# A change to a kernel

A Trainium2 kernel in raw Bass. Each change is traced through the code before it is run; then its result is given, and at the end why.

## The inputs

The reference program's inputs, by name, type and shape:

~~~text
L0_attn_a_x: float32 [8, 256, 128]
L0_attn_a_Wq: float32 [128, 128]
L0_attn_a_Wk: float32 [128, 128]
L0_attn_a_Wv: float32 [128, 128]
L0_attn_a_Wo: float32 [128, 128]
L0_attn_b_w_qkv: float32 [128, 3072]
L0_attn_b_w_out: float32 [1024, 128]
L0_ffn_gate_w: float32 [8, 128]
L0_ffn_gate_b: float32 [8]
L0_ffn_w1: float32 [8, 256, 128]
L0_ffn_b1: float32 [8, 256]
L0_ffn_w3: float32 [8, 256, 128]
L0_ffn_b3: float32 [8, 256]
L0_ffn_w2: float32 [8, 128, 128]
L0_ffn_b2: float32 [8, 128]
L0_ffn_sw1: float32 [256, 128]
L0_ffn_sb1: float32 [256]
L0_ffn_sw3: float32 [256, 128]
L0_ffn_sb3: float32 [256]
L0_ffn_sw2: float32 [128, 128]
L0_ffn_sb2: float32 [128]
L1_attn_a_W_Q: float32 [128, 128]
L1_attn_a_W_K: float32 [128, 128]
L1_attn_a_W_V: float32 [128, 128]
L1_attn_a_W_O: float32 [128, 128]
L1_attn_b_W_up: float32 [128, 256]
L1_attn_b_b_up: float32 [256]
L1_attn_b_conv_w: float32 [128, 3]
L1_attn_b_conv_b: float32 [128]
L1_attn_b_W_delta: float32 [128, 128]
L1_attn_b_b_delta: float32 [128]
L1_attn_b_W_B: float32 [128, 64]
L1_attn_b_b_B: float32 [64]
L1_attn_b_W_C: float32 [128, 64]
L1_attn_b_b_C: float32 [64]
L1_attn_b_A_log: float32 [128, 64]
L1_attn_b_D_skip: float32 [128]
L1_attn_b_W_down: float32 [128, 128]
L1_attn_b_b_down: float32 [128]
L1_ffn_gate_w: float32 [32, 128]
L1_ffn_w_gate_up: float32 [32, 128, 128]
L1_ffn_w_down: float32 [32, 64, 128]
L1_ffn_shared_w_gate_up: float32 [128, 128]
L1_ffn_shared_w_down: float32 [64, 128]
~~~

## The kernel

This version passes the check below. Parts that the changes do not touch are left out, as marked.

~~~python
from contextlib import ExitStack
import concourse.bass as bass
from concourse import mybir
LAYERS = 8
PASSES = 4
ALU = mybir.AluOpType
ACT = mybir.ActivationFunctionType
AX_X = mybir.AxisListType.X
F32 = mybir.dt.float32
BF16 = mybir.dt.bfloat16
F32R = mybir.dt.float32r
P = 128
T = 512
NT = T // P
L = 256
NB = T // L
H = 16
DA = 8
DB = 64
# ... lines 20 to 31 left out
def tables():
# ... lines 33 to 35 left out
    half = layout([("sel0", (E0 + 1) * P), ("sel1", (E1 // 2) * P), ("pick", 16 * P), ("lower", P), ("ones", P), ("hide", P),
# ... lines 37 to 53 left out
class Core:
    def __init__(self, nc, ctx, const_in, half_in, weights_in, up_in):
        self.nc, self.ctx = nc, ctx
        self.const_in, self.half_in, self.weights_in, self.up_in = const_in, half_in, weights_in, up_in
        self.const_at, self.half_at, self.group_at = tables()
        sb = self.sb
        self.const = sb("const", [P, self.const_at[1]])
        self.half = sb("half", [P, self.half_at[1]], BF16)
# ... lines 62 to 70 left out
        self.banks = ctx.enter_context(nc.psum_tensor("banks", [P, 8, 512], F32))
        self.bank = [self.banks[:, i, :] for i in range(8)]
        self.tokens = [ctx.enter_context(nc.semaphore(f"tokens{p}")) for p in range(PASSES)]
        self.half_loaded = ctx.enter_context(nc.semaphore("half_loaded"))
        self.loaded_first = ctx.enter_context(nc.semaphore("loaded_first"))
        self.loaded = ctx.enter_context(nc.semaphore("loaded"))
        self.w_loaded = [ctx.enter_context(nc.semaphore(f"w_loaded{g}")) for g in range(6)]
        self.up_loaded = [ctx.enter_context(nc.semaphore(f"up_loaded{n}")) for n in range(2)]
# ... lines 79 to 82 left out
    def sb(self, name, shape, dt=F32):
        return self.ctx.enter_context(self.nc.sbuf_tensor(name, shape, dt, side="left"))
    def hold_weights(self, ctx, groups):
        for g in groups:
            self.weights[g] = ctx.enter_context(
                self.nc.sbuf_tensor(f"weights{g}", [P, self.group_at[g][1]], F32, side="left"))
    def hold_up(self, ctx, n):
        width = self.up_at[n][1]
        self.up_high[n] = ctx.enter_context(self.nc.sbuf_tensor(f"up_high{n}", [P, width], F32R, side="left"))
        self.up_low[n] = ctx.enter_context(self.nc.sbuf_tensor(f"up_low{n}", [P, width], F32R, side="left"))
    def hold_whole(self, ctx, n, side):
        self.up_whole[n] = ctx.enter_context(
            self.nc.sbuf_tensor(f"up_whole{n}", [P, self.up_at[n][1]], F32, side=side))
    def room(self, number):
        home, side = ExitStack(), ("right", "left")[number % 2]
        def sb(name, shape, dt=F32):
            return home.enter_context(self.nc.sbuf_tensor(f"{name}_{number}", shape, dt, side=side))
        return home, sb
    def table(self, act, name):
        if self.table_set != name:
            act.preload_act_table_set(name)
            self.table_set = name
    def load_tables(self, sp):
        rest = self.const_at[0]["cosq"][0]
        sp.dma_start(self.weights[0][:], self.weights_in[0]).then_inc(self.w_loaded[0], 16)
        sp.dma_start(self.const[:, rest:], self.const_in[:, rest:]).then_inc(self.loaded, 16)
        sp.dma_start(self.up_whole[0][:], self.up_in[0]).then_inc(self.up_loaded[0], 16)
        sp.dma_start(self.half[:], self.half_in).then_inc(self.half_loaded, 16)
        for g in range(1, 6):
            sp.dma_start(self.weights[g][:], self.weights_in[g]).then_inc(self.w_loaded[g], 16)
    def c(self, name):
        at, width = self.const_at[0][name]
        return self.const[:, at:at + width]
# ... lines 116 to 124 left out
    def semaphores(self, layer, names):
        self.generations.pop(0).close()
        self.generations.append(self.ctx.enter_context(ExitStack()))
        self.opened += 1
        return {n: self.generations[-1].enter_context(self.nc.semaphore(f"{layer}{self.opened}_{n}")) for n in names}
    def zero_stale(self, engine, mine):
        if self.stale is not None and self.stale != mine:
            for nums in runs(sorted(s.num for s in self.stale.values())):
                engine.sem_clear(nums)
        self.stale = mine
# ... lines 135 to 142 left out
class Chain:
    def __init__(self, sem):
        self.sem, self.count = sem, 0
    def on(self, engine):
        def link(ins):
            self.count += 1
            ins.then_inc(self.sem, 1)
            engine.wait_ge(self.sem, self.count)
        return link
class Following:
    def __init__(self, piece, engine, nxt, host):
        self.piece, self.engine, self.done = piece, engine, 0
# ... lines 155 to 160 left out
    def rest(self):
        while self.done < self.count:
            self.piece(self.engine, 0, self.done)
            self.done += 1
class Stage:
    def __init__(self, s, home, pieces, within, tensor, scalar, gpsimd, vector, run, prepared=None, sync=None):
        self.s, self.home, self.pieces, self.within, self.run = s, home, pieces, within, run
# ... lines 168 to 171 left out
def keep_clock(k, pe, n, bank=5):
    for _ in range(n):
        pe.matmul(k.bank[bank][:], k.h("identb"), k.half[:, 0:512], start=True, stop=True)
def turn_in(k, x_in, nxt):
# ... lines 176 to 178 left out
    with ExitStack() as ctx:
        tok = ctx.enter_context(nc.sbuf_tensor("tok_in", [P, PASSES, NT, P], F32, side="left"))
        block = ctx.enter_context(nc.Block(no_gpsimd_drain=True))
        @block.sync
        def _(sp):
            k.zero_stale(sp, s)
            first = k.const_at[0]["cosq"][0]
            sp.dma_start(tok[:, 0], x_in[0].rearrange("(j p) d -> p j d", p=P)).then_inc(k.tokens[0], 16)
            sp.dma_start(k.const[:, 0:first], k.const_in[:, 0:first]).then_inc(k.loaded_first, 16)
            for p in range(1, PASSES):
                sp.dma_start(tok[:, p], x_in[p].rearrange("(j p) d -> p j d", p=P)).then_inc(k.tokens[p], 16)
            k.load_tables(sp)
        @block.tensor
        def _(pe):
            pe.wait_ge(k.loaded_first, 16)
            def turn(p):
                pe.wait_ge(k.tokens[p], 16)
                if p == 3:
                    pe.wait_ge(s["copied"], 1)
                for j in range(NT):
                    ins = pe.transpose(k.bank[BANKS[p]][:, j * P:(j + 1) * P], tok[:, p, j, :], k.c("ident"))
                ins.then_inc(s["turned"], 1)
            turn(0)
            pe.wait_ge(s["copied"], 1)
            nxt.tensor(pe, 0, 0)
            turn(1)
            nxt.tensor(pe, 0, 1)
            turn(2)
            turn(3)
            for n in range(2, nxt.pieces):
                nxt.tensor(pe, 0, n)
        @block.scalar
        def _(act):
            k.table(act, "natural_log_exp_and_others")
            for n in range(nxt.pieces):
                nxt.scalar(act, 0, n)
        @block.gpsimd
        def _(pool):
            for n in range(nxt.pieces):
                nxt.gpsimd(pool, 0, n)
        @block.vector
        def _(dve):
            dve.memset(k.base[:], 0.0)
            for p in range(PASSES):
                dve.wait_ge(s["turned"], p + 1)
# ... lines 224 to 253 stand in the diff
    pe.matmul(out, w_high, x_low, start=False, stop=False)
    return pe.matmul(out, w_low, x_high, start=False, stop=True)
PREP = ["n_cent", "n_sq", "n_copy", "n_var", "n_ln", "n_rstd", "n_out", "x_high", "x_low"]
def prepare_tensor(k, pe, s, p, n):
    if n == 0:
        pe.matmul(k.bank[7][:], k.c("centre"), k.x[:, p, :], start=True, stop=True).then_inc(s["n_cent"], 1)
# ... lines 260 to 263 left out
def prepare_scalar(k, act, s, p, n):
    if n == 0:
# ... lines 266 to 269 left out
        act.activation(k.xc[:], k.bank[7][:], ACT.Copy).then_inc(s["n_copy"], 1)
    if n == 1:
        act.wait_ge(s["n_var"], p + 1)
        k.table(act, "natural_log_exp_and_others")
        act.activation(k.sq[:], k.bank[7][:], ACT.Ln, bias=k.c("eps")).then_inc(s["n_ln"], 1)
        act.wait_ge(s["n_ln"], p + 1)
        act.activation(k.sq[:], k.sq[:], ACT.Exp, scale=-0.5).then_inc(s["n_rstd"], 1)
# ... lines 277 to 279 left out
def cut_scalar(k, act, s, p, x_high):
    act.wait_ge(s["n_out"], p + 1)
    act.activation(x_high[:, p % 2, :], k.xn[:, p % 2, :], ACT.Copy).then_inc(s["x_high"], 1)
# ... lines 283 to 286 left out
ROUTE = ["logits", "r_diff", "r_exp", "r_mask", "r_count", "r_split", "r_turned", "r_rows"]
def route_logits(k, pe, s, p, g, experts):
    pe.wait_ge(s["n_out"], p + 1)
    for j in range(NT):
        ins = pe.matmul(k.bank[7][:, j * experts:(j + 1) * experts], k.xn[:, p % 2, j * P:(j + 1) * P],
                        k.w(g, "gate"), start=True, stop=True)
    ins.then_inc(s["logits"], 1)
def route_counts(k, pe, s, p, experts, mask):
    pe.wait_ge(s["r_mask"], p + 1)
    for j in range(NT + 1):
        out = k.bank[7][:, j * experts:(j + 1) * experts]
        for i in range(min(j, NT)):
            ins = pe.matmul(out, k.h("ones"), mask[:, i, :], start=(i == 0), stop=(i == j - 1 and j == NT))
        if j < NT:
            ins = pe.matmul(out, k.h("lower"), mask[:, j, :], start=(j == 0), stop=True)
    ins.then_inc(s["r_count"], 1)
def route_turn(k, pe, s, p, split):
    pe.wait_ge(s["r_split"], p + 1)
    rows = split.shape[2]
    turned = k.bank[7][:].bitcast(BF16)
    for j in range(NT):
        ins = pe.transpose(turned[0:rows, j * P:(j + 1) * P], split[:, j, :], k.h("identb"))
    ins.then_inc(s["r_turned"], 1)
def route_exp(act, s, p, buf):
    act.wait_ge(s["r_diff"], p + 1)
    act.activation(buf["exp"][:], buf["diff"][:], ACT.Exp).then_inc(s["r_exp"], 1)
def route_vector(k, dve, s, link, buf, p, n, experts, choices, bias, seg, cap):
    E = experts
    logits = k.bank[7][:, 0:NT * E].rearrange("p (j e) -> p j e", e=E)
# ... lines 316 to 319 left out
    cw = buf["cw"][:, :, 0:E]
# ... lines 321 to 361 left out
        link(dve.tensor_copy(part(0), buf["cw"][:]))
# ... lines 363 to 366 left out
    if n == 5:
        dve.wait_ge(s["r_turned"], p + 1)
        rows = 3 * W
        dve.tensor_copy(buf["rows"][0:rows, p % 2, :], k.bank[7][:].bitcast(BF16)[0:rows, 0:T]) \
            .then_inc(s["r_rows"], 1)
def route_buffers(sb, experts, width, base):
    full = [P, NT, experts]
    buf = {n: sb("r_" + n, full) for n in ("diff", "exp", "score", "over", "equal", "rank")}
    buf["best"] = sb("r_best", [P, NT, 8])
    buf["top"], buf["sum"] = sb("r_top", [P, NT]), sb("r_sum", [P, NT])
    buf["cw"], buf["rest"] = sb("r_cw", [P, NT, width]), sb("r_rest", [P, NT, width])
    buf["split"] = sb("r_split", [P, NT, 3 * width], BF16)
    buf["rows"] = sb("r_rows", [P, 2, T], BF16)
# ... lines 380 to 382 left out
def linear_attention(k, number):
    nc = k.nc
    G, N = 0, DA
# ... lines 386 to 388 left out
    s = k.semaphores("lin", ["q", "k", "links", "q_low", "k_low", "feat", "ksum", "prod", "den", "floor", "inv", "qn",
                             "v", "kv", "state", "weighted", "y", "done", "keep", "up_high", "up_low"] + PREP)
    w = lambda name: k.w(G, name)
    links = Chain(s["links"])
    home, sb = k.room(number)
    q, qn, kk = sb("lin_q", [P, T]), sb("lin_qn", [P, 2, T]), sb("lin_k", [P, 2, T])
    q_low, k_low = sb("lin_q_low", [P, T]), sb("lin_k_low", [P, T])
    ksum, prod, inv = sb("lin_ksum", [P, T]), sb("lin_prod", [P, T]), sb("lin_inv", [P, T])
    def tensor(pe, p, n):
# ... lines 398 to 413 left out
        if n == 5:
# ... lines 415 to 417 left out
            if p >= 1:
                pe.wait_ge(s["floor"], p)
            pe.matmul(k.bank[5][:], k.c("heads"), prod[:], start=True, stop=True).then_inc(s["den"], 1)
    def scalar(act, p, n):
        link = links.on(act)
        if n == 0:
            if p == 0:
                act.wait_ge(k.loaded_first, 16)
            prepare_scalar(k, act, s, p, 0)
        if n == 1:
            prepare_scalar(k, act, s, p, 1)
        if n == 2:
            if p >= 1:
                act.wait_ge(s["feat"], 2 * p)
            act.wait_ge(s["q"], p + 1)
            link(act.activation(q_low[:], k.bank[3][:], ACT.Relu, scale=-1.0))
            act.activation(q_low[:], q_low[:], ACT.Exp, scale=-1.0).then_inc(s["q_low"], 1)
# ... lines 435 to 440 stand in the diff
        if n == 4:
            pool.wait_ge(s["ksum"], p + 1)
            pool.tensor_tensor(prod[:], ksum[:], q[:], ALU.mult).then_inc(s["prod"], 1)
        if n == 6:
            pool.wait_ge(s["inv"], p + 1)
            pool.tensor_tensor(qn[:, p % 2, :], q[:], inv[:], ALU.mult).then_inc(s["qn"], 1)
    def vector(dve, p, n):
        if n == 3:
# ... lines 449 to 453 left out
            if p >= 1:
                dve.wait_ge(s["qn"], p)
            dve.scalar_tensor_tensor(q[:], k.bank[3][:], 0.0, q_low[:], ALU.max, ALU.add).then_inc(s["feat"], 1)
            dve.wait_ge(s["k_low"], p + 1)
            dve.scalar_tensor_tensor(kk[:, p % 2, :], k.bank[4][:], 0.0, k_low[:], ALU.max, ALU.add) \
                .then_inc(s["feat"], 1)
        if n == 4:
            dve.wait_ge(s["feat"], 2 * p + 2)
            dve.tensor_tensor_scan(ksum[:], k.bank[2][:], kk[:, p % 2, :], 0.0, ALU.mult, ALU.add) \
# ... lines 463 to 471 stand in the diff
        with nc.Block(no_gpsimd_drain=True) as block:
            programs(nxt, block, kv, state, weighted)
    def programs(nxt, block, kv, state, weighted):
        @block.sync
        def _(sp):
            k.zero_stale(sp, s)
        @block.tensor
        def _(pe):
# ... lines 480 to 493 left out
            def project(g):
                p, e = g // N, g % N
                pe.wait_ge(s["weighted"], g + 1)
                if e == 0 and p >= 1:
                    pe.wait_ge(s["done"], p)
# ... lines 499 to 505 left out
                    value(g + 2)
                ahead(g // N + 1, g % N)
                if g >= 1:
                    project(g - 1)
            project(ALL - 1)
            follow.rest()
# ... lines 512 to 523 stand in the diff
            follow = Following(nxt.gpsimd, pool, nxt, "lin")
            gpsimd(pool, 0, 6)
            for g in range(ALL):
                p, e = g // N, g % N
                pool.wait_ge(s["state"], g + 1)
                if e == 0:
                    pool.wait_ge(s["qn"], p + 1)
                if g >= 2:
                    pool.wait_ge(s["y"], g - 1)
                pool.tensor_tensor(weighted[:, g % 2, :], state[:, g % 2, :], qn[:, p % 2, :], ALU.mult) \
# ... lines 534 to 545 left out
        def _(dve):
            follow = Following(nxt.vector, dve, nxt, "lin")
            def residual(p):
                dve.wait_ge(s["y"], N * (p + 1))
                dve.tensor_tensor(k.x[:, p, :], k.x[:, p, :], k.bank[6][:], ALU.add).then_inc(s["done"], 1)
# ... lines 551 to 569 left out
    return Stage(s, home, 5, {}, tensor, scalar, gpsimd, vector, run)
def biased_ffn(k, number):
    nc = k.nc
    G, N, W = 1, E0 + 1, E0 + 1
    CW = (4, 6)
    ALL = PASSES * N
    s = k.semaphores("ffn0", ["dve", "h", "cw", "h1", "h3", "gate", "linear", "tanh", "act", "down",
                              "cw_turned", "cw_rows", "summed", "done"] + PREP + ROUTE)
    w = lambda name: k.w(G, name)
    links = Chain(s["dve"])
    home, sb = k.room(number)
# ... lines 581 to 583 left out
    def tensor(pe, p, n):
# ... lines 585 to 598 left out
        if n == 8:
            pe.wait_ge(s["r_rows"], p + 1)
# ... lines 601 to 603 left out
    def scalar(act, p, n):
        if n == 0:
            prepare_scalar(k, act, s, p, 0)
        if n == 2:
            prepare_scalar(k, act, s, p, 1)
        if n == 3:
            cut_scalar(k, act, s, p, x_high)
        if n == 5:
            route_exp(act, s, p, buf)
        if n == 8:
            act.wait_ge(s["cw_turned"], p + 1)
            act.activation(cwr[0:W, p % 2, :], k.bank[7][0:W, :], ACT.Copy).then_inc(s["cw_rows"], 1)
# ... lines 616 to 619 left out
        link = links.on(dve)
# ... lines 621 to 630 left out
    def run(nxt):
        s1 = [sb(f"ffn0_s1{c}", [P, 2, T]) for c in "gl"]
        hg, hl = sb("ffn0_hg", [P, 2, T]), sb("ffn0_hl", [P, 2, T])
        th = sb("ffn0_th", [P, 2, T])
        p1 = sb("ffn0_p1", [P, T])
        a = sb("ffn0_a", [P, 2, T])
        with nc.Block(no_gpsimd_drain=True) as block:
            programs(nxt, block, s1, hg, hl, th, p1, a)
    def programs(nxt, block, s1, hg, hl, th, p1, a):
        @block.sync
        def _(sp):
            k.zero_stale(sp, s)
        @block.tensor
        def _(pe):
# ... lines 645 to 661 left out
            def spread_weights(g):
                p, e = g // N, g % N
                if e == 0:
                    pe.wait_ge(s["r_rows"], p + 1)
                if g >= 2:
                    pe.wait_ge(s["act"], g - 1)
                pe.matmul(k.bank[CW[g % 2]][:], k.h("sel0")[0:3 * W, e * P:(e + 1) * P], buf["rows"][0:3 * W, p % 2, :],
                          start=True, stop=True).then_inc(s["cw"], 1)
            def down(g):
                p, e = g // N, g % N
                pe.wait_ge(s["act"], g + 1)
                if e == 0 and p >= 1:
                    pe.wait_ge(s["done"], p)
                pe.matmul(k.bank[5][:], w(f"w2{e}"), a[:, g % 2, :], start=(e == 0), stop=False) \
                    .then_inc(s["down"], 1)
# ... lines 677 to 694 left out
        def _(act):
# ... lines 696 to 707 left out
            for g in range(ALL):
# ... lines 709 to 714 left out
                act.activation(th[:, g % 2, :], hg[:, g % 2, :], ACT.Tanh, scale=ALPHA / 2).then_inc(s["tanh"], 1)
# ... lines 716 to 723 left out
        def _(pool):
            follow = Following(nxt.gpsimd, pool, nxt, "ffn0")
            for g in range(ALL):
                pool.wait_ge(s["h3"], 2 * g + 1)
                pool.tensor_scalar(hg[:, g % 2, :], hg[:, g % 2, :], LIMIT, -BIG, ALU.min, ALU.max) \
                    .then_inc(s["gate"], 1)
                pool.wait_ge(s["h3"], 2 * g + 2)
                pool.tensor_scalar(hl[:, g % 2, :], hl[:, g % 2, :], LIMIT, -LIMIT, ALU.min, ALU.max) \
                    .then_inc(s["linear"], 1)
                if g // N + 1 < PASSES:
                    gpsimd(pool, g // N + 1, g % N)
                else:
                    follow.slot(g % N)
            follow.rest()
        @block.vector
        def _(dve):
# ... lines 740 to 748 left out
            def residual(p):
                dve.wait_ge(s["summed"], p + 1)
                dve.tensor_tensor(k.x[:, p, :], k.x[:, p, :], k.bank[5][:], ALU.add).then_inc(s["done"], 1)
            hidden(0)
            hidden(1)
            for g in range(ALL):
                dve.wait_ge(s["tanh"], g + 1)
# ... lines 756 to 760 left out
                dve.wait_ge(s["cw"], g + 1)
                if g >= 2:
                    dve.wait_ge(s["down"], g - 1)
                dve.tensor_tensor(a[:, g % 2, :], p1[:], k.bank[CW[g % 2]][:], ALU.mult).then_inc(s["act"], 1)
# ... lines 765 to 775 left out
def rotary_attention(k, number):
# ... lines 777 to 783 left out
    s = k.semaphores("rot", ["proj", "roped", "q", "k", "km", "vm", "cleared", "scores", "max", "probs", "turned", "pt", "pv",
# ... lines 785 to 788 left out
    table = lambda name: spread(k.c(name), [P, NB, L], 1)
    two = lambda ap: ap.rearrange("p (b t) -> p b t", b=NB)
    home, sb = k.room(number)
# ... lines 792 to 794 left out
    def tensor(pe, p, n):
        if n == 6:
# ... lines 797 to 801 left out
            if p >= 2:
                pe.wait_ge(s["done"], p - 1)
# ... lines 804 to 819 left out
    def scalar(act, p, n):
        if n == 6:
            prepare_scalar(k, act, s, p, 0)
        if n == 7:
            prepare_scalar(k, act, s, p, 1)
        if n == 13:
            act.wait_ge(s["proj"], 5 * p + 5)
            act.wait_ge(s["cleared"], 1)
            for c in range(4):
                heads = vm[:, p % 2].rearrange("p t (j c) x -> p t j c x", c=4)
                ins = act.activation(heads[:, :, :, c, c * DA:(c + 1) * DA],
                                     k.bank[7][:].rearrange("p (t j c e) -> p t j c e", t=NT, j=4, c=4)[:, :, :, c, :],
                                     ACT.Copy)
            ins.then_inc(s["vm"], 1)
# ... lines 834 to 858 left out
    def run(nxt):
        pin = sb("rot_pin", [P, RING, 2, 3 * P])
        pt = sb("rot_pt", [P, 2, 2, 3 * P])
        low = sb("rot_low", [P, RING, 2, 2])
        den, inv = sb("rot_den", [P, 2, NT, H]), sb("rot_inv", [P, NT, H])
        wide = sb("rot_wide", [P, NT, H, DA])
        raw, ot = sb("rot_raw", [P, T]), sb("rot_ot", [P, T])
        k.hold_whole(home, 1, "right")
        with nc.Block(no_gpsimd_drain=True) as block:
            programs(nxt, block, pin, pt, low, den, inv, wide, raw, ot)
    def programs(nxt, block, pin, pt, low, den, inv, wide, raw, ot):
        @block.sync
        def _(sp):
            sp.dma_start(k.up_whole[1][:], k.up_in[1]).then_inc(k.up_loaded[1], 16)
            k.zero_stale(sp, s)
        @block.tensor
        def _(pe):
            follow = Following(nxt.tensor, pe, nxt, "rot")
            def ahead(p, n):
# ... lines 878 to 880 left out
                if n == 6:
                    pe.wait_ge(s["vm"], PASSES)
                    pe.wait_ge(s["done"], PASSES - 1)
# ... lines 884 to 903 left out
            def turn(i):
                pe.wait_ge(s["probs"], i + 1)
                if i >= 1:
                    pe.wait_ge(s["pt"], i)
                for m in range(2):
                    for n in range(3):
                        ins = pe.transpose(k.bank[4 + m][:, n * P:(n + 1) * P],
                                           pin[:, i % RING, m, n * P:(n + 1) * P], k.c("ident"))
                ins.then_inc(s["turned"], 1)
# ... lines 913 to 956 left out
        def _(act):
            follow = Following(nxt.scalar, act, nxt, "rot")
            for i in range(ALL):
                p, b, c, jj = stage(i)
                act.wait_ge(s["max"], i + 1)
                if i >= RING:
                    act.wait_ge(s["turned"], i - RING + 1)
                if i % NS == 0 and p >= 2:
                    act.wait_ge(s["inv"], p - 1)
# ... lines 966 to 978 left out
        def _(pool):
            follow = Following(nxt.gpsimd, pool, nxt, "rot")
            pool.wait_ge(k.up_loaded[1], 16)
            def widen(p):
                pool.wait_ge(s["inv"], p + 1)
                pool.tensor_copy(wide[:], spread(inv[:], [P, NT, H, DA], 3)).then_inc(s["wide"], 1)
            for p in range(PASSES):
                if p >= 1:
                    for n in range(NS):
                        gpsimd(pool, p, n)
                if p >= 1:
                    widen(p - 1)
                for i in (2 * p, 2 * p + 1):
                    cols = cuts[i]
                    pool.tensor_copy(k.up_high[1][:, cols], k.up_whole[1][:, cols]).then_inc(s["up_high"], 1)
                    pool.wait_ge(s["up_high"], i + 1)
                    pool.tensor_tensor(k.up_low[1][:, cols], k.up_whole[1][:, cols],
                                       k.up_high[1][:, cols].bitcast(F32), ALU.subtract).then_inc(s["up_low"], 1)
            follow.rest()
            widen(PASSES - 1)
        @block.vector
        def _(dve):
# ... lines 1001 to 1006 left out
            def invert(p):
                dve.wait_ge(s["probs"], NS * (p + 1))
                if p >= 1:
                    dve.wait_ge(s["wide"], p)
                dve.reciprocal(inv[:], den[:, p % 2]).then_inc(s["inv"], 1)
            def take(p):
                dve.wait_ge(s["pv"], NS * (p + 1))
                dve.tensor_copy(raw[:], k.bank[6][:]).then_inc(s["raw"], 1)
# ... lines 1015 to 1020 left out
            def residual(p):
                dve.wait_ge(s["y"], p + 1)
                dve.tensor_tensor(k.x[:, p, :], k.x[:, p, :], k.bank[7][:], ALU.add).then_inc(s["done"], 1)
            for i in range(ALL + DEEP):
# ... lines 1025 to 1029 left out
                if i >= DEEP:
                    n = i - DEEP
                    dve.wait_ge(s["turned"], n + 1)
# ... lines 1033 to 1054 left out
def wide_attention(k, number):
# ... lines 1056 to 1060 left out
    s = k.semaphores("wide", ["proj", "moved", "v", "v_in", "scores", "max", "probs", "rden", "scaled", "turned",
                              "pt", "pv", "ot", "y", "done"] + PREP)
    at, _ = k.group_at[G][0]["wqkv"]
    wcol = lambda n: k.weights[G][:, at + n * P:at + (n + 1) * P]
    pair_of = lambda i: (i // NS, i % NS // NB, i % NB)
    home, sb = k.room(number)
# ... lines 1067 to 1087 left out
    def values(pe, c):
        p, half, j = c // 8, c % 8 // 4, c % 4
# ... lines 1090 to 1097 left out
    def move(act, n):
# ... lines 1099 to 1102 left out
        act.activation(part[:, r, :], k.bank[7][:], ACT.Copy,
                       scale=float(DB) ** -0.5 if n % 2 == 0 else 1.0).then_inc(s["moved"], 1)
    def store_values(dve, c):
        p, half, j = c // 8, c % 8 // 4, c % 4
        dve.wait_ge(s["v"], c + 1)
        if p >= 1:
            dve.wait_ge(s["pv"], NS * (p - 1) + 8 * (half + 1))
# ... lines 1110 to 1121 left out
    def scalar(act, p, n):
        if n in (0, 1):
            prepare_scalar(k, act, s, 0, n)
        if n in (3, 5):
            move(act, (n - 3) // 2)
# ... lines 1127 to 1132 left out
    def run(nxt):
        pin = sb("wide_pin", [P, RING, 2, T])
        pt = sb("wide_pt", [P, 2, 2, T])
        low, den, rden = sb("wide_low", [P, RING, 4]), sb("wide_den", [P, RING, 4]), sb("wide_rden", [P, RING, 4])
        ot = sb("wide_ot", [P, HP, T])
        with nc.Block(no_gpsimd_drain=True) as block:
            programs(nxt, block, pin, pt, low, den, rden, ot)
    def programs(nxt, block, pin, pt, low, den, rden, ot):
        @block.sync
        def _(sp):
            k.zero_stale(sp, s)
        @block.tensor
        def _(pe):
# ... lines 1146 to 1164 left out
            def turn(i):
                pe.wait_ge(s["scaled"], i + 1)
                if i >= 1:
                    pe.wait_ge(s["pt"], i)
                for m in range(2):
                    for key in range(2):
                        for t in range(2):
                            ins = pe.transpose(k.bank[4 + m][:, key * L + t * P:key * L + (t + 1) * P],
                                               pin[:, i % RING, m, t * L + key * P:t * L + (key + 1) * P], k.c("ident"))
                ins.then_inc(s["turned"], 1)
            def weigh(i):
# ... lines 1176 to 1180 left out
                if i % NS == 0 and p >= 1:
                    pe.wait_ge(s["done"], p)
# ... lines 1183 to 1227 left out
        def _(act):
            follow = Following(nxt.scalar, act, nxt, "wide")
            move(act, 2)
            for i in range(ALL + 2):
# ... lines 1232 to 1234 left out
                if i < ALL:
                    act.wait_ge(s["max"], i + 1)
                    if i >= RING:
                        act.wait_ge(s["turned"], i - RING + 1)
# ... lines 1239 to 1251 left out
                if i >= 2 and i % 2 == 1:
# ... lines 1253 to 1256 left out
                    act.activation(ot[:, pair % HP, :], k.bank[6][:], ACT.Copy).then_inc(s["ot"], 1)
            follow.rest()
        @block.gpsimd
        def _(pool):
            follow = Following(nxt.gpsimd, pool, nxt, "wide")
            for i in range(ALL):
                pool.wait_ge(s["rden"], i + 1)
                for m in range(2):
                    for t in range(2):
                        n, part = 2 * m + t, pin[:, i % RING, m, t * L:(t + 1) * L]
                        ins = pool.tensor_scalar(part, part, rden[:, i % RING, n:n + 1], 1.0, ALU.mult, ALU.mult)
                ins.then_inc(s["scaled"], 1)
                if i % NS == 8 and i // NS + 1 < PASSES:
                    prepare_gpsimd(k, pool, s, i // NS + 1)
                if i // NS == PASSES - 1:
                    follow.slot(i % NS)
            follow.rest()
        @block.vector
        def _(dve):
            follow = Following(nxt.vector, dve, nxt, "wide")
            def residual(p):
                dve.wait_ge(s["y"], p + 1)
                dve.tensor_tensor(k.x[:, p, :], k.x[:, p, :], k.bank[6][:], ALU.add).then_inc(s["done"], 1)
            def invert(i):
                dve.wait_ge(s["probs"], i + 1)
                dve.reciprocal(rden[:, i % RING, :], den[:, i % RING, :]).then_inc(s["rden"], 1)
            for i in range(ALL + 2):
                p, at_slot = i // NS, i % NS
                if i >= 2:
                    dve.wait_ge(s["turned"], i - 1)
# ... lines 1287 to 1290 left out
                if 1 <= i <= ALL:
                    invert(i - 1)
# ... lines 1293 to 1304 left out
                    residual(p - 1)
            residual(PASSES - 1)
            follow.rest()
    return Stage(s, home, 9, {"ffn0": (1, 2, 3, 4, 5, 6, 7, 8, 9)}, tensor, scalar, gpsimd, vector, run)
def capped_ffn(k, number):
    nc = k.nc
    G, N = 4, E1 // 2 + 1
# ... lines 1312 to 1318 stand in the diff
    home, sb = k.room(number)
    buf = route_buffers(sb, E1, E1, k.base[:, number // 7, :])
    x_high, x_low = sb("ffn1_x_high", [P, 2, T], F32R), sb("ffn1_x_low", [P, 2, T], F32R)
    def tensor(pe, p, n):
        if n == 0:
            if p == 0:
                pe.wait_ge(k.w_loaded[G], 16)
            if p >= 1:
                pe.wait_ge(s["r_rows"], p)
# ... lines 1328 to 1336 left out
    def scalar(act, p, n):
        if n == 0:
            prepare_scalar(k, act, s, p, 0)
        if n == 2:
            prepare_scalar(k, act, s, p, 1)
        if n == 4:
            cut_scalar(k, act, s, p, x_high)
        if n == 6:
            route_exp(act, s, p, buf)
    def gpsimd(pool, p, n):
        if n == 3:
            prepare_gpsimd(k, pool, s, p)
    def vector(dve, p, n):
        link = links.on(dve)
        if n == 4:
            cut_vector(k, dve, s, p, x_high, x_low)
        if n in (5, 6, 7, 8, 11, 13):
# ... lines 1354 to 1373 stand in the diff
                if n == 0:
                    pe.wait_ge(s["r_rows"], PASSES)
                follow.slot(n)
            def up(g):
                p, n = g // N, g % N
                if n == 0:
                    pe.wait_ge(s["n_out"], p + 1)
# ... lines 1381 to 1392 left out
            def spread_weights(g):
                p, n = g // N, g % N
                c = p * (N - 1) + n - 1
                if n == 1:
                    pe.wait_ge(s["r_rows"], p + 1)
                if c >= 2:
                    pe.wait_ge(s["act"], g - 1 if n >= 3 else g - 2)
                pe.matmul(k.bank[CW[c % 2]][:], k.h("sel1")[0:3 * E1, (n - 1) * P:n * P],
                          buf["rows"][0:3 * E1, p % 2, :], start=True, stop=True).then_inc(s["cw"], 1)
            def down(g):
                p, n = g // N, g % N
                pe.wait_ge(s["act"], g + 1)
                if n == 0 and p >= 1:
                    pe.wait_ge(s["done"], p)
                rows = rows_of(n)
                pe.matmul(k.bank[5][:], w("sd" if n == 0 else f"d{n - 1}")[0:rows, :], a[0:rows, g % (LAG + 1), :],
                          start=(n == 0), stop=(n == N - 1)).then_inc(s["down"], 1)
# ... lines 1410 to 1413 left out
            for g in range(ALL):
                if 1 <= g < ALL - 3:
                    up(g + 3)
                ahead(g // N + 1, g % N)
                if g % N:
                    spread_weights(g)
                if g >= LAG:
                    down(g - LAG)
            for g in range(ALL - LAG, ALL):
# ... lines 1423 to 1432 stand in the diff
                if g >= 2:
                    act.wait_ge(s["g_read"], g - 1)
                act.activation(th[0:rows, i, :], k.bank[i][0:rows, :], ACT.Tanh, scale=0.5).then_inc(s["tanh"], 1)
                if g >= 3 and (g - 3) // N + 1 < PASSES:
# ... lines 1437 to 1445 stand in the diff
            for p in range(1, PASSES):
                prepare_gpsimd(k, pool, s, p)
            follow.rest()
        @block.vector
        def _(dve):
            follow = Following(nxt and nxt.vector, dve, nxt, "ffn1")
            def hidden(g):
                rows = slice(0, rows_of(g % N))
                i, o = g % 2, p1[:, g % RING, :]
                dve.wait_ge(s["tanh"], g + 1)
                dve.scalar_tensor_tensor(o[rows], th[rows, i, :], 1.0, k.bank[i][rows, :], ALU.add, ALU.mult) \
                    .then_inc(s["g_read"], 1)
                dve.wait_ge(s["g_read"], g + 1)
                dve.wait_ge(s["u"], g + 1)
                dve.tensor_tensor(o[rows], o[rows], k.bank[2 + i][rows, :], ALU.mult).then_inc(s["u_read"], 1)
            def weigh(g):
                p, n = g // N, g % N
                c = p * (N - 1) + n - 1
                o = p1[:, g % RING, :]
                dve.wait_ge(s["u_read"], g + 1)
                if g >= LAG + 1:
                    dve.wait_ge(s["down"], g - LAG)
                if n == 0:
                    dve.tensor_scalar(a[0:64, g % (LAG + 1), :], o[0:64], 0.5, None, ALU.mult).then_inc(s["act"], 1)
                else:
                    dve.wait_ge(s["cw"], c + 1)
                    dve.tensor_tensor(a[:, g % (LAG + 1), :], o, k.bank[CW[c % 2]][:], ALU.mult).then_inc(s["act"], 1)
            def residual(p):
                dve.wait_ge(s["down"], (p + 1) * N)
                dve.tensor_tensor(k.x[:, p, :], k.x[:, p, :], k.bank[5][:], ALU.add).then_inc(s["done"], 1)
# ... lines 1476 to 1493 left out
    return Stage(s, home, N, {"rot": (0,) * 6 + (1, 3, 5, 7, 8, 10, 11, 12, 14, 17),
                              "ssm": (0,) * 8 + tuple(min(N, n // 3 + 1) for n in range(56))},
                 tensor, scalar, gpsimd, vector, run, prepared)
def state_space(k, number):
# ... lines 1498 to 1502 left out
    s = k.semaphores("ssm", ["left", "left_in", "right", "right_in", "tanh_r", "conv", "tanh_c", "x", "delta", "z", "e", "u",
                             "ln", "b", "b_in", "c", "c_in", "gate", "ready", "rest", "split", "packed0", "packed1", "packed2", "packed3",
                             "bc", "a", "da", "dbx", "h", "hc", "red", "gated", "down", "dve", "acts", "resets", "done"] + PREP)
    w = lambda name: k.w(G, name)
    links, acts = Chain(s["dve"]), Chain(s["acts"])
    home, sb = k.room(number)
    two = lambda ap: ap.rearrange("p (b t) -> p b t", b=NB)
    left = sb("ssm_left", [P, NB, L + 2])
# ... lines 1511 to 1519 left out
    def sync(sp, p):
        sp.wait_ge(s["split"], 6 * (p + 1))
        if p >= 2:
            sp.wait_ge(s["bc"], 2 * NP * (p - 1))
# ... lines 1524 to 1527 left out
    def tensor(pe, p, n):
        if n == 7:
# ... lines 1530 to 1534 left out
            if p >= 2:
                pe.wait_ge(s["done"], p - 1)
# ... lines 1537 to 1539 left out
        if n == 15:
            pe.wait_ge(s["n_out"], p + 1)
            pe.matmul(k.bank[7][:], w("left"), k.xn[:, p % 2, :], start=True, stop=True).then_inc(s["left"], 1)
# ... lines 1543 to 1555 left out
    def scalar(act, p, n):
        link = acts.on(act)
# ... lines 1558 to 1563 left out
        if n == 16:
            act.wait_ge(s["left"], p + 1)
# ... lines 1566 to 1570 left out
        if n == 21:
            k.table(act, "exp_and_others")
            act.wait_ge(s["right_in"], p + 1)
            act.activation(gate[:, p % 2, :], right[:], ACT.Tanh, scale=0.5).then_inc(s["tanh_r"], 1)
            act.wait_ge(s["conv"], p + 1)
            act.activation(tc[:], conv[:], ACT.Tanh, scale=0.5).then_inc(s["tanh_c"], 1)
# ... lines 1577 to 1580 left out
        if n == 29:
# ... lines 1582 to 1584 left out
            act.activation(e[:], e[:], ACT.Exp, scale=-1.0).then_inc(s["e"], 1)
# ... lines 1586 to 1591 left out
        if n == 35:
            act.wait_ge(s["u"], p + 1)
            act.activation(ln[:], u[:], ACT.Ln).then_inc(s["ln"], 1)
        if n in (39, 40):
# ... lines 1596 to 1600 left out
            act.activation(parts[:, v, 0, :], (delta, dx)[v][:], ACT.Copy).then_inc(s["split"], 1)
        if n in (43, 44, 47, 48):
            part, v = (n - 39) // 4, (n - 39) % 4
            act.wait_ge(s["rest"], 4 * p + 2 * (part - 1) + v + 1)
            act.activation(parts[:, v, part, :], rest[:, v, :], ACT.Copy).then_inc(s["split"], 1)
    def gpsimd(pool, p, n):
        if n == 12:
            prepare_gpsimd(k, pool, s, p)
        if n in (41, 42, 45, 46):
            part, v = (n - 41) // 4, (n - 41) % 2
            whole = (delta, dx)[v][:] if part == 0 else rest[:, v, :]
            pool.wait_ge(s["split"], 6 * p + 2 * part + v + 1)
            pool.tensor_tensor(rest[:, v, :], whole, parts[:, v, part, :], ALU.subtract).then_inc(s["rest"], 1)
    taps = w("conv_w")
    def vector(dve, p, n):
        link = links.on(dve)
# ... lines 1617 to 1651 left out
    def run(nxt):
        y, gated = sb("ssm_y", [P, T]), sb("ssm_gated", [P, T])
        dbx = sb("ssm_dbx", [P, AHEAD, T])
        h, hc = sb("ssm_h", [P, HOLD, T]), sb("ssm_hc", [P, HOLD, T])
        with nc.Block(no_gpsimd_drain=True) as block:
            programs(nxt, block, y, gated, dbx, h, hc)
    def programs(nxt, block, y, gated, dbx, h, hc):
        @block.sync
        def _(sp):
            k.zero_stale(sp, s)
            for p in range(1, PASSES):
                sync(sp, p)
        @block.tensor
        def _(pe):
# ... lines 1666 to 1686 left out
            def project(p):
# ... lines 1688 to 1692 left out
                pe.matmul(k.bank[7][:], w("down"), gated[:], start=True, stop=True).then_inc(s["down"], 1)
            pe.wait_ge(s["resets"], 1)
            for i in range(ALL + HOLD):
# ... lines 1696 to 1703 left out
                elif i < ALL:
                    if i % NP == 8:
                        pe.wait_ge(s["done"], PASSES - 1)
# ... lines 1707 to 1711 left out
        def _(act):
            follow = Following(nxt.scalar, act, nxt, "ssm")
            act.activation(k.a_neg[:], w("a_log"), ACT.Exp).then_inc(s["a"], 1)
            act.wait_ge(s["a"], 2)
            for i in range(ALL):
                act.wait_ge(s["bc"], 2 * i + 1)
                spot_i = two(k.bank[DELTA[i % AHEAD]])[:, :, 1:]
                act.activation(spot_i, spot_i, ACT.Exp, scale=k.a_neg[:, i % NP:i % NP + 1]).then_inc(s["da"], 1)
                if i < ALL - NP:
                    scalar(act, i // NP + 1, i % NP)
                else:
                    follow.slot(i % NP)
            follow.rest()
        @block.gpsimd
        def _(pool):
            follow = Following(nxt.gpsimd, pool, nxt, "ssm")
            for i in range(ALL):
                pool.wait_ge(s["h"], i + 1)
                if i >= HOLD:
                    pool.wait_ge(s["red"], i - HOLD + 1)
                if i % NP == 0:
                    pool.wait_ge(s["c_in"], i // NP + 1)
                pool.tensor_tensor(hc[:, i % HOLD, :], h[:, i % HOLD, :], cm[:, i // NP % 2, :], ALU.mult) \
                    .then_inc(s["hc"], 1)
                if i < ALL - NP:
                    gpsimd(pool, i // NP + 1, i % NP)
                else:
                    follow.slot(i % NP)
            follow.rest()
        @block.vector
        def _(dve):
            link = links.on(dve)
# ... lines 1744 to 1755 left out
            def residual(p):
                dve.wait_ge(s["down"], p + 1)
                dve.scalar_tensor_tensor(k.x[:, p, :], k.bank[7][:], w("b_down"), k.x[:, p, :], ALU.add, ALU.add) \
                    .then_inc(s["done"], 1)
# ... lines 1760 to 1788 left out
    return Stage(s, home, NP, {"ffn1": (8, 12, 13, 17, 19, 20, 23, 26, 29, 32, 36, 39, 41, 43, 45, 47, NP)},
                 tensor, scalar, gpsimd, vector, run, sync=sync)
def hybrid_kernel(nc, x_in, const_in, half_in, weights_in, up_in, x_out):
    with ExitStack() as ctx:
        k = Core(nc, ctx, const_in, half_in, weights_in, up_in)
        first, second = ExitStack(), ExitStack()
        k.hold_weights(first, (0, 1, 2))
        k.hold_up(first, 0)
        k.s_in = k.semaphores("turn_in", ["turned", "copied"])
        present = PLAN[0](k, 0)
        k.hold_whole(present.home, 0, "right")
        turn_in(k, x_in, present)
        for n in range(LAYERS):
            if n == 4:
# ... lines 1803 to 1813 stand in the diff
    import numpy as np
    import concourse.bacc as bacc
    from concourse.bass_utils import run_bass_kernel_spmd
    const_at, half_at, group_at = tables()
    v = {name: np.ascontiguousarray(a) for name, a in inputs.items()}
    f32 = np.dtype("float32")
    const = np.zeros((P, const_at[1]), f32)
    half = np.zeros((P, half_at[1]), f32)
# ... lines 1822 to 1829 left out
    put(const, const_at[0], "ident", np.eye(P))
# ... lines 1831 to 1834 left out
    scale = 1.0 / np.sqrt(np.float64(DA))
    cos, sin = np.cos(angle.astype(np.float64)), np.sin(angle.astype(np.float64)) * sign
    put(const, const_at[0], "cosq", cos * scale)
    put(const, const_at[0], "sinq", sin * scale)
# ... lines 1839 to 1848 left out
    put(const, const_at[0], "seg0", np.tile(np.arange(E0) != 0, NT)[None, :])
    put(const, const_at[0], "seg1", np.tile(np.arange(E1) != 0, NT)[None, :])
    for e in range(E0 + 1):
# ... lines 1852 to 1854 left out
        half[:, at:at + P] = sel
    for p in range(E1 // 2):
# ... lines 1857 to 1861 left out
        half[:, at:at + P] = sel
    for c in range(16):
# ... lines 1864 to 1868 left out
        half[:, at:at + P] = sel
    put(half, half_at[0], "lower", tri)
    put(half, half_at[0], "hide", np.where(tri.T, 0.0, -BIG))
    put(half, half_at[0], "ones", 1.0)
    put(half, half_at[0], "identb", np.eye(P))
    half = half.astype(np.dtype("bfloat16"))
# ... lines 1875 to 1949 left out
~~~

## The check

Each version is built for the chip and then run in the instruction-level simulator with its race detector on. The run must end, and the outputs must be finite and agree with the reference within bounds. A version can fail by a data race, a semaphore race, a deadlock, NaN or inf, wrong values, a read of memory that it has not written, or a refusal by the build. The simulator fills memory that was never written with NaN and refuses most reads of bytes that still belong to an earlier tile.

## Change 1, to the kernel above

~~~diff
--- before.py
+++ after.py
@@ -224,30 +224,6 @@
                 dve.tensor_copy(k.x[:, p, :], k.bank[BANKS[p]][:]).then_inc(s["copied"], 1)
             for n in range(nxt.pieces):
                 nxt.vector(dve, 0, n)
-def turn_out(k, x_out):
-    nc = k.nc
-    s = k.semaphores("turn_out", ["turned", "copied", "stored"])
-    with ExitStack() as ctx:
-        tok = ctx.enter_context(nc.sbuf_tensor("tok_out", [P, PASSES, NT, P], F32, side="left"))
-        block = ctx.enter_context(nc.Block(no_gpsimd_drain=True))
-        @block.sync
-        def _(sp):
-            k.zero_stale(sp, s)
-            for p in range(PASSES):
-                sp.wait_ge(s["copied"], p + 1)
-                sp.dma_start(x_out[p].rearrange("(j p) d -> p j d", p=P), tok[:, p]).then_inc(s["stored"], 16)
-            sp.wait_ge(s["stored"], 16 * PASSES)
-        @block.tensor
-        def _(pe):
-            for p in range(PASSES):
-                for j in range(NT):
-                    ins = pe.transpose(k.bank[p][:, j * P:(j + 1) * P], k.x[:, p, j * P:(j + 1) * P], k.c("ident"))
-                ins.then_inc(s["turned"], 1)
-        @block.vector
-        def _(dve):
-            for p in range(PASSES):
-                dve.wait_ge(s["turned"], p + 1)
-                dve.tensor_copy(tok[:, p].rearrange("p j d -> p (j d)"), k.bank[p][:]).then_inc(s["copied"], 1)
 def cut_product(pe, out, weights, tokens):
     (w_high, w_low), (x_high, x_low) = weights, tokens
     pe.matmul(out, w_high, x_high, start=True, stop=False)
@@ -435,6 +411,13 @@
             act.wait_ge(s["k"], p + 1)
             link(act.activation(k_low[:], k.bank[4][:], ACT.Relu, scale=-1.0))
             act.activation(k_low[:], k_low[:], ACT.Exp, scale=-1.0).then_inc(s["k_low"], 1)
+        if n == 6:
+            invert(act, p)
+    def invert(act, p):
+        link = links.on(act)
+        act.wait_ge(s["floor"], p + 1)
+        link(act.activation(inv[:], inv[:], ACT.Ln))
+        act.activation(inv[:], inv[:], ACT.Exp, scale=-1.0).then_inc(s["inv"], 1)
     def gpsimd(pool, p, n):
         if n == 1:
             prepare_gpsimd(k, pool, s, p)
@@ -463,9 +446,9 @@
                 .then_inc(s["ksum"], 1)
         if n == 6:
             dve.wait_ge(s["den"], p + 1)
+            if p >= 1:
+                dve.wait_ge(s["qn"], p)
             dve.tensor_scalar(inv[:], k.bank[5][:], 1e-6, None, ALU.max).then_inc(s["floor"], 1)
-            dve.wait_ge(s["floor"], p + 1)
-            dve.reciprocal(inv[:], inv[:]).then_inc(s["inv"], 1)
     def run(nxt):
         kv, state = sb("lin_kv", [P, 2, T]), sb("lin_state", [P, 2, T])
         weighted = sb("lin_weighted", [P, 2, T])
@@ -512,12 +495,14 @@
         @block.scalar
         def _(act):
             follow = Following(nxt.scalar, act, nxt, "lin")
+            scalar(act, 0, 6)
             act.wait_ge(k.up_loaded[0], 16)
             for p in range(1, PASSES):
                 for n in range(3):
                     scalar(act, p, n)
                 for cols in cuts[3 * p - 3:3 * p]:
                     act.activation(k.up_high[0][:, cols], k.up_whole[0][:, cols], ACT.Copy).then_inc(s["up_high"], 1)
+                scalar(act, p, 6)
             follow.rest()
         @block.gpsimd
         def _(pool):
@@ -1312,7 +1297,8 @@
     CW = (4, 6)
     RING, LAG = 5, 2
     ALL = PASSES * N
-    s = k.semaphores("ffn1", ["dve", "g", "u", "cw", "tanh", "g_read", "u_read", "act", "down", "done"] + PREP + ROUTE)
+    s = k.semaphores("ffn1", ["dve", "g", "u", "cw", "tanh", "g_read", "u_read", "act", "down", "done",
+                              "turned", "copied", "stored"] + PREP + ROUTE)
     w = lambda name: k.w(G, name)
     rows_of = lambda n: 64 if n == 0 else P
     links = Chain(s["dve"])
@@ -1354,20 +1340,47 @@
             route_vector(k, dve, s, link, buf, p, (5, 6, 7, 8, 11, 13).index(n), E1, K1, None, "seg1", True)
     def prepared(pe):
         pe.wait_ge(s["r_rows"], 1)
-    def run(nxt):
+    def run(nxt, x_out=None):
+        tok = sb("tok_out", [P, PASSES, NT, P]) if nxt is None else None
         th, p1, a = sb("ffn1_th", [P, 2, T]), sb("ffn1_p1", [P, RING, T]), sb("ffn1_a", [P, LAG + 1, T])
         with nc.Block(no_gpsimd_drain=True) as block:
-            programs(nxt, block, th, p1, a)
-    def programs(nxt, block, th, p1, a):
+            programs(nxt, block, th, p1, a, tok, x_out)
+    def programs(nxt, block, th, p1, a, tok, x_out):
         @block.sync
         def _(sp):
             k.zero_stale(sp, s)
             if nxt and nxt.sync:
                 nxt.sync(sp, 0)
+            if nxt is None:
+                for p in range(PASSES):
+                    whole = x_out[p].rearrange("(j p) d -> p j d", p=P)
+                    if p + 1 < PASSES:
+                        sp.wait_ge(s["copied"], p + 1)
+                        sp.dma_start(whole, tok[:, p]).then_inc(s["stored"], 16)
+                    else:
+                        for half in range(2):
+                            sp.wait_ge(s["copied"], PASSES + half)
+                            sp.dma_start(whole[:, 2 * half:2 * half + 2], tok[:, p, 2 * half:2 * half + 2]) \
+                                .then_inc(s["stored"], 16)
+                sp.wait_ge(s["stored"], 16 * (PASSES + 1))
         @block.tensor
         def _(pe):
             follow = Following(nxt and nxt.tensor, pe, nxt, "ffn1")
+            def turn(p):
+                pe.wait_ge(s["done"], p + 1)
+                pe.wait_ge(s["r_rows"], min(p + 3, PASSES))
+                if p >= 1:
+                    pe.wait_ge(s["copied"], p)
+                for j in range(NT):
+                    ins = pe.transpose(k.bank[7][:, j * P:(j + 1) * P], k.x[:, p, j * P:(j + 1) * P], k.c("ident"))
+                    if p + 1 == PASSES and j == 1:
+                        ins.then_inc(s["turned"], 1)
+                ins.then_inc(s["turned"], 1)
             def ahead(p, n):
+                if nxt is None and n == 0 and p >= 3:
+                    pe.wait_ge(s["copied"], p - 2)
+                if nxt is None and n == 15 and p >= 2:
+                    turn(p - 2)
                 if p < PASSES:
                     tensor(pe, p, n)
                     return
@@ -1423,10 +1436,15 @@
                 down(g)
             follow.rest()
             keep_clock(k, pe, WARM["residual"], bank=3)
+            if nxt is None:
+                turn(PASSES - 1)
         @block.scalar
         def _(act):
             follow = Following(nxt and nxt.scalar, act, nxt, "ffn1")
             k.table(act, "exp_and_others")
+            def take(p):
+                act.wait_ge(s["turned"], p + 1)
+                act.activation(tok[:, p].rearrange("p j d -> p (j d)"), k.bank[7][:], ACT.Copy).then_inc(s["copied"], 1)
             for g in range(ALL):
                 rows, i = rows_of(g % N), g % 2
                 act.wait_ge(s["g"], g + 1)
@@ -1437,9 +1455,20 @@
                     scalar(act, (g - 3) // N + 1, (g - 3) % N)
                 elif g >= 3:
                     follow.slot((g - 3) % N)
+                if nxt is None and g >= 3 + N and (g - 3) % N == 15:
+                    take((g - 3) // N - 1)
                 k.table(act, "exp_and_others")
             follow.rest()
-            k.table(act, "natural_log_exp_and_others")
+            if nxt is None:
+                take(PASSES - 2)
+                act.wait_ge(s["turned"], PASSES)
+                act.activation(tok[:, PASSES - 1, 0:2].rearrange("p j d -> p (j d)"), k.bank[7][:, 0:2 * P], ACT.Copy) \
+                    .then_inc(s["copied"], 1)
+                act.wait_ge(s["turned"], PASSES + 1)
+                act.activation(tok[:, PASSES - 1, 2:4].rearrange("p j d -> p (j d)"), k.bank[7][:, 2 * P:4 * P], ACT.Copy) \
+                    .then_inc(s["copied"], 1)
+            else:
+                k.table(act, "natural_log_exp_and_others")
         @block.gpsimd
         def _(pool):
             follow = Following(nxt and nxt.gpsimd, pool, nxt, "ffn1")
@@ -1803,11 +1832,13 @@
                 first.close()
                 k.hold_up(second, 1)
             following = PLAN[n + 1](k, n + 1) if n + 1 < LAYERS else None
-            present.run(following)
+            if following:
+                present.run(following)
+            else:
+                present.run(None, x_out)
             present.home.close()
             present = following
         second.close()
-        turn_out(k, x_out)
 PLAN = [linear_attention, biased_ffn, wide_attention, biased_ffn,
         rotary_attention, capped_ffn, state_space, capped_ffn]
 def kernel(**inputs):
~~~

### Trace

1. The hunks, in order.
- `turn_out` is removed, with its `tok_out`, banks 0 to 3 and its own `turned`, `copied`, `stored`.
- `linear_attention.scalar` gains `n == 6`: `invert` runs Ln and Exp on `inv` on ScalarE; it uses `floor`, `inv`, `links`.
- Vector `n == 6` gains a wait on `qn` and loses its `floor` wait and the reciprocal.
- The ScalarE program of `lin` calls `scalar(act, 0, 6)` first and `scalar(act, p, 6)` after the cuts.
- `capped_ffn` gains the semaphores `turned`, `copied`, `stored`.
- `run` allocates `tok` `[P, 4, 4, 128]` f32 for the last layer; sync stores it; TensorE gains `turn(p)` into bank 7, called from `ahead`.
- `turn(PASSES - 1)` follows `keep_clock`; ScalarE gains `take(p)`.
- `take` is called in the loop and after it; the last pass is copied in two halves.
- `hybrid_kernel` passes `x_out` to the last layer.

2. The value of `inv`. It is `max(bank5, 1e-6)`, so Ln is finite, and `exp(-ln x)` is 1/x. The last table set printed before `lin` is `natural_log_exp_and_others`, which holds both functions. ScalarE on SBUF f32 is legal.

3. The ordering of `inv`. VectorE writes it and increments `floor`; ScalarE waits `floor >= p+1`; `link` orders Ln before Exp; GpSimd waits `inv >= p+1` and increments `qn`. The write of pass p+1 waits `qn >= p+1`, so it follows both ScalarE's writes and GpSimd's read. `links` is used on ScalarE only in the printed lines, so the count stays in program order.

4. Can `invert(p)` block ScalarE in a cycle? `floor` of pass p needs `den`, `prod`, `ksum`, `feat`, `q_low`, `k_low` of pass p, and ScalarE issues those before `invert(p)`. `qn >= p` needs `invert(p-1)`, also earlier. The place where GpSimd consumes `up_high` is left out.

5. When `turn` runs. `ahead(g // N + 1, g % N)` with `n == 15`: argument 2 gives `turn(0)` at g = N+15, 3 gives `turn(1)` at 2N+15, 4 gives `turn(2)` at 3N+15. The stage has vector pieces up to 13 and the table "rot" ends at 17, and `N` is passed as the piece count, which fits N = 17; E1 itself is left out. N above 15 is needed for these calls to exist.

6. Bank 7 before `turn(q)`. The routing of pass q+2 uses bank 7 in `ahead(q+2, n)`, and its last reader is the `r_rows` copy at vector piece 13. `turn(0)` waits `r_rows >= 3`, `turn(1)` and `turn(2)` wait `r_rows >= 4`. That copy for pass 2 brings `r_rows` to 3, so the transposes follow it. `done >= q+1` orders the read of `k.x[:, q]` after `residual(q)`. `turn(1)` waits `copied >= 1`, `turn(2)` waits `copied >= 2`.

7. Bank 7 after `take(q)`. The next TensorE write is `tensor(pe, 3, 0)` at g = 2N, guarded by `copied >= 3-2 = 1`. For argument 4 the wait is `copied >= 2`, and no stage follows. ScalarE runs `take(0)` at g = N+18, that is 35 for N = 17, while TensorE waits at g = 34. Does ScalarE reach 35 without TensorE passing 34? `up(g + 3)` is issued before `ahead`, so `up(37)` is already issued; ScalarE needs `s["g"] >= 36` and `g_read >= 34`, which depend on earlier ups and on VectorE. The waits inside `up` and the VectorE loop are left out; the printed ones show no cycle.

8. `take` counts. The loop condition holds at g = 35 and g = 52; the next, g = 69, exceeds ALL = 68. So `take(0)` and `take(1)` run in the loop and `take(2)` after it: `copied` is 1, 2, 3. `turned` is 1, 2, 3 after the three turns. `turn(3)` waits `done >= 4`, `r_rows >= 4`, `copied >= 3`, so bank 7 is free when it starts.

9. The split of the last pass. In `turn(3)`, `if p + 1 == PASSES and j == 1: ins.then_inc(s["turned"], 1)` brings `turned` to 4 after transposes j = 0, 1, which write columns 0 to 255 of bank 7. Transposes j = 2, 3 follow with no wait and write columns 256 to 511 of the same bank on all 128 partitions; j = 3 brings `turned` to 5. ScalarE runs `act.wait_ge(s["turned"], PASSES)`, that is 4, and then reads `k.bank[7][:, 0:2 * P]`.

10. Is that read ordered against transposes j = 2 and 3? It waits only for j = 1. TensorE does not wait on `copied >= 4` before j = 2, and ScalarE waits for `turned >= 5` only before its second copy. `banks` is `[P, 8, 512]` f32, so columns 0 to 511 are one 2 KiB bank. The bytes are disjoint, but the Trainium skill, "PSUM — Partial Sum Buffer", states that a TensorE write and a ScalarE read on the same bank and quadrant collide even at disjoint columns, and that guarding must go by bank, not by address. Both accesses span all four quadrants. No semaphore separates them on any schedule: an unordered PSUM bank conflict.

11. The stores. Sync waits `copied >= 1, 2, 3`, then 4 and 5 for the halves; each `copied` comes from ScalarE in program order, after the write of the `tok` part that the DMA reads. Five DMAs give `stored` = 80 = `16 * (PASSES + 1)`, and the only wait is for the full total. The DRAM ranges `whole[:, 0:2]` and `whole[:, 2:4]` are disjoint. Every part of `tok` is written before it is stored.

12. The removed block. Its order after the last residual came from the block boundary; `done >= p+1` replaces it. Its `zero_stale` cleared semaphores that nothing used later. The three new semaphores also join layer 5; the semaphore total cannot be formed from the printed lines.

13. Space. `tok` is 4·4·128·4 = 8192 bytes per partition, now live beside the buffers of layer 7. `first.close()` has freed weight groups by then; the total cannot be formed.

14. Weighing. The `invert` path and the first three turns close on printed waits. The deadlock and space questions rest partly on omitted lines and show no fault. The one fault found is the first-half copy of bank 7 running unordered with transposes j = 2, 3 of `turn(3)`. The forecast is a PSUM bank conflict at the end of the last layer, reported as a data race; a pass is expected only if the detector compares bytes rather than banks.

Verdict before the run: it fails with a data race (chance of passing: 22 in 100).

### Result

The version failed with a data race.

~~~text
PsumBankConflict: PSUM bank conflict (core 0): Activation READ(banks) and the earlier PE WRITE(banks) both use PSUM bank 7, partitions 0-31, and nothing orders them: the earlier instruction is PE instruction #5677 and engine Activation is only synchronized with PE instructions through #5675.
Prior Instruction I-19601 :  PE Matmult out=[dt.float32@banks_set+3968:[[4096, 128], [1, 128]]] in=[dt.float32@const_set+256:[[2469, 128], [1, 128]], dt.float32@x_resid_set+1920:[[2048, 128], [1, 128]]] start_tensor_calc=True stop_tensor_calc=True is_transpose=True tile_size=(128, 128) tile_position=(0, 0)  update:S[ffn19_turned]++1
Current Instruction I-19856 : ACT Activation wait:S[ffn19_turned]>=4 out=[dt.float32@tok_out_7_set+1536:[[2048, 128], [1, 256]]] in=[dt.float32@banks_set+3584:[[4096, 128], [1, 256]], 0, 1, 0] func=ActivationFunctionType.Copy  update:S[ffn19_copied]++1
~~~

## Trying a fix

Step 10 found it: `ffn19_turned` >= 4 covers PE #5675, transpose j = 1, while #5677 at offset 3968 is j = 3, in bank 7. The two halves need separate banks; bank 3 keeps the split and is idle after `keep_clock` and `done`.

~~~diff
--- before.py
+++ after.py
@@ -1373,5 +1373,6 @@
                     pe.wait_ge(s["copied"], p)
                 for j in range(NT):
-                    ins = pe.transpose(k.bank[7][:, j * P:(j + 1) * P], k.x[:, p, j * P:(j + 1) * P], k.c("ident"))
+                    out = k.bank[3 if p + 1 == PASSES and j >= 2 else 7]
+                    ins = pe.transpose(out[:, j * P:(j + 1) * P], k.x[:, p, j * P:(j + 1) * P], k.c("ident"))
                     if p + 1 == PASSES and j == 1:
                         ins.then_inc(s["turned"], 1)
@@ -1466,5 +1467,5 @@
                     .then_inc(s["copied"], 1)
                 act.wait_ge(s["turned"], PASSES + 1)
-                act.activation(tok[:, PASSES - 1, 2:4].rearrange("p j d -> p (j d)"), k.bank[7][:, 2 * P:4 * P], ACT.Copy) \
+                act.activation(tok[:, PASSES - 1, 2:4].rearrange("p j d -> p (j d)"), k.bank[3][:, 2 * P:4 * P], ACT.Copy) \
                     .then_inc(s["copied"], 1)
             else:
~~~

The first copy reads bank 7, whose last writer is then j = 1, while j = 2 and 3 write bank 3; the second copy waits for `turned` at 5. VectorE's last read of bank 3 precedes `done` at 4, which `turn` awaits, and `keep_clock` is earlier in TensorE's queue. No count or space changes. A second fault among omitted lines, such as in the final order of accesses, remains a small risk. Chance of passing: 93 in 100.

The patched version passed the check.

The run confirms that two banks for the two halves remove the conflict, and that counts and outputs hold; the patched version was not run on a chip. The patch cures the fault: no TensorE write follows the first copy's wait into bank 7, and the patch adds no wait. Nothing of the change is given up; the split of the last pass stays. That bank 3 has no other late user rests partly on left-out lines.

## Why change 1 failed

The deciding rule is in the Trainium skill, "PSUM — Partial Sum Buffer": two engines may not use one bank and quadrant unordered, whatever the columns. The removed `turn_out` kept it, since it incremented `turned` only after the fourth transpose into each bank, and the next pass wrote another bank.

A chip would be harmed when the two overlap (not run): that page reports `PSUM_COLLISION` and mostly wrong data for the colliding reader.

The trace in hindsight. Steps 9 and 10 decided it, and they hold. One clause of step 4 is false as written: of the six semaphores it lists, ScalarE increments only `q_low` and `k_low`; `den` comes from TensorE, `prod` from GpSimd, `ksum` and `feat` from VectorE. This did not touch the verdict.

Step 5 inferred N = 17 without E1, and the counts of steps 7 and 8 rest on it. Steps 4 and 7 rested on left-out waits, steps 12 and 13 on totals that could not be formed. The patched version keeps the lines those steps judged, so in the build and simulator there is no deadlock and no shortage of semaphores or space. The doubt of step 14 is settled: for these two accesses to PSUM by different engines the detector compares banks, not bytes.

To carry over. When a change splits a PSUM evacuation so that a copy starts after part of the TensorE writes, check that the remaining writes go to another bank or quadrant, or wait for that copy; disjoint columns of one bank do not separate them.
